# A change to a kernel

A Trainium2 kernel in raw Bass. Each change is traced through the code before it is run; then its result is given, and at the end why.

## The kernel

This version passes the check below.

~~~python
from contextlib import ExitStack
import concourse.bass as bass
from concourse import mybir
F32 = mybir.dt.float32
I32 = mybir.dt.int32
ALU = mybir.AluOpType
ACT = mybir.ActivationFunctionType
P = 128
B, D = 512, 128
FIELDS = 26
VECS = FIELDS + 1
QUAD = 32
TILES = B // P
GROUP = P // QUAD
GROUPS = P // GROUP
STEPS = (VECS + GROUP - 1) // GROUP
COLS = STEPS * GROUP
FILL = 8
FILLS = GROUPS // FILL
N1, N2 = 512, 256
C1, C2 = N1 // P, N2 // P
BLOCKS = [list(range(k, min(k + 4, VECS))) for k in range(0, VECS, 4)]
HALF = 15
HALF_BLOCK = 4
def build(nc, x, ids, tables, w1_pairs, w1_dense, b1, w2, b2, w3, out):
    x_v = x.rearrange("(p t) d -> p t d", t=TILES)
    ids_v = ids.rearrange("(p t) f -> p t f", t=TILES)
    with ExitStack() as ctx:
        def sb(name, shape, dt=F32):
            return ctx.enter_context(nc.sbuf_tensor(name, shape, dt))
        def pb(name, shape):
            return ctx.enter_context(nc.psum_tensor(name, shape, F32))
        def sem(name):
            return ctx.enter_context(nc.semaphore(name))
        ident = sb("ident", [P, P])
        idx = sb("idx", [P, FIELDS], I32)
        rows = sb("rows", [P, VECS, D])
        xt = sb("xt", [D, P, QUAD])
        zt = sb("zt", [P, STEPS, P])
        w1p_sb = sb("w1p_sb", [P, STEPS, N1])
        w1d_sb = sb("w1d_sb", [P, N1])
        w2_sb = sb("w2_sb", [P, C1, N2])
        w3_sb = sb("w3_sb", [P, C2])
        b1_sb = sb("b1_sb", [P, C1])
        b2_sb = sb("b2_sb", [P, C2])
        h1 = sb("h1", [P, C1, P])
        h2 = sb("h2", [P, C2, P])
        y_sb = sb("y_sb", [P, TILES])
        tp = pb("tp", [P, 2, 4, P])
        gram = pb("gram", [P, 2, FILL, P])
        ps1 = pb("ps1", [P, C1, P])
        ps2 = pb("ps2", [P, 4, P])
        s_sp = sem("sp_cleared")
        s_pool = sem("pool_cleared")
        s_zero = sem("ident_zeroed")
        s_ident = sem("ident_ready")
        s_pad = sem("pads_zeroed")
        s_idx = [sem("idx_low_in"), sem("idx_high_in")]
        s_dense = sem("dense_in")
        s_rows = [sem(f"rows_in_{k}") for k in range(len(BLOCKS))]
        s_w1 = sem("w1_in")
        s_w2 = sem("w2_in")
        s_tr = [sem(f"transposed_{k}") for k in range(len(BLOCKS))]
        s_xt = sem("xt_ready")
        s_gram = sem("gram_ready")
        s_za = sem("z_copied_act")
        s_zv = sem("z_copied_dve")
        s_l1 = sem("layer1_ready")
        s_h1 = sem("h1_ready")
        s_l2 = sem("layer2_ready")
        s_h2 = sem("h2_ready")
        s_l3 = sem("layer3_ready")
        s_y = sem("y_ready")
        s_out = sem("out_written")
        block = ctx.enter_context(nc.Block())
        nb = len(BLOCKS)
        gathers = [16 * sum(p > 0 for p in blk) for blk in BLOCKS]
        def z_copies(eng, k, samples, done):
            for s in samples:
                for q in range(GROUP):
                    src = gram[QUAD * s:QUAD * s + QUAD, k % 2, :, s * COLS + q:(s + 1) * COLS:GROUP]
                    dst = zt[QUAD * q:QUAD * q + QUAD, :, GROUP * FILL * k + s:GROUP * FILL * (k + 1):GROUP]
                    dst = dst.rearrange("p j g -> p g j")
                    last = (eng.activation(dst, src, ACT.Copy) if done is s_za else eng.tensor_copy(dst, src))
            last.then_inc(done, 1)
        @block.sync
        def _(sp):
            with sp.Fori(0, TILES) as t:
                for k in range(HALF_BLOCK):
                    sp.wait_ge(s_tr[k], t + 1)
                sp.sem_inc(s_sp, 1)
                sp.dma_start(idx[:, 0:HALF], ids_v[:, bass.ds(t, 1), 0:HALF]).then_inc(s_idx[0], 16)
                sp.dma_start(rows[:, 0, :], x_v[:, bass.ds(t, 1), :]).then_inc(s_dense, 16)
                for k in range(HALF_BLOCK, nb):
                    sp.wait_ge(s_tr[k], t + 1)
                sp.sem_inc(s_sp, 1)
                sp.dma_start(idx[:, HALF:FIELDS], ids_v[:, bass.ds(t, 1), HALF:FIELDS]).then_inc(s_idx[1], 16)
            sp.wait_ge(s_y, TILES + 1)
            sp.dma_start(out.rearrange("(p t) o -> p (t o)", t=TILES), y_sb[:, :]).then_inc(s_out, 16)
            sp.wait_ge(s_out, 16)
        @block.gpsimd
        def _(pool):
            pool.memset(ident[:, :], 0.0).then_inc(s_zero, 1)
            pool.wait_ge(s_zero, 1)
            pool.affine_select(out=ident[:, :], in_=ident[:, :], compare_op=ALU.not_equal, fill=1.0,
                               base=0, pattern=[[-1, P]], channel_multiplier=1).then_inc(s_ident, 1)
            with pool.Fori(0, TILES) as t:
                for k, blk in enumerate(BLOCKS):
                    if k in (0, HALF_BLOCK):
                        pool.wait_ge(s_idx[k // HALF_BLOCK], 16 * t + 16)
                        for m in (range(HALF_BLOCK) if k == 0 else range(HALF_BLOCK, nb)):
                            pool.wait_ge(s_tr[m], t + 1)
                        pool.sem_inc(s_pool, 1)
                    for p in blk:
                        if p > 0:
                            f = p - 1
                            pool.indirect_dma_start(
                                rows[:, p, :], None, tables[f][:, :],
                                bass.IndirectOffsetOnAxis(ap=idx[:, f:f + 1], axis=0),
                            ).then_inc(s_rows[k], 16)
        @block.scalar
        def _(act):
            act.wait_ge(s_idx[0], 16)
            act.sem_inc(s_za, 1)
            act.sem_inc(s_h1, 1)
            act.sem_inc(s_y, 1)
            act.dma_start(w1p_sb[:, :, :], w1_pairs).then_inc(s_w1, 16)
            act.dma_start(w1d_sb[:, :], w1_dense).then_inc(s_w1, 16)
            act.dma_start(w2_sb[:, :, :], w2.rearrange("(c p) n -> p c n", p=P)).then_inc(s_w2, 16)
            act.dma_start(w3_sb[:, :], w3).then_inc(s_w2, 16)
            act.dma_start(b1_sb[:, :], b1).then_inc(s_w2, 16)
            act.dma_start(b2_sb[:, :], b2).then_inc(s_w2, 16)
            act.wait_ge(s_w2, 64)
            with act.Fori(0, TILES) as t:
                act.wait_ge(s_l1, t + 1)
                for k in range(FILLS):
                    act.wait_ge(s_gram, FILLS * t + (k + 2))
                    z_copies(act, k, (0, 1), s_za)
                act.wait_ge(s_l1, t + 2)
                for c in range(C1):
                    act.activation(h1[:, c, :], ps1[:, c, :], ACT.Relu, bias=b1_sb[:, c:c + 1]).then_inc(s_h1, 1)
                act.wait_ge(s_l2, t + 1)
                for c in range(C2):
                    act.activation(h2[:, c, :], ps2[:, c, :], ACT.Relu, bias=b2_sb[:, c:c + 1]).then_inc(s_h2, 1)
                act.wait_ge(s_l3, t + 1)
                act.activation(y_sb[:, bass.ds(t, 1)], ps2[:, C2, 0:1], ACT.Copy).then_inc(s_y, 1)
        @block.vector
        def _(dve):
            dve.sem_inc(s_xt, 1)
            dve.sem_inc(s_zv, 1)
            dve.memset(xt[:, :, VECS:QUAD], 0.0).then_inc(s_pad, 1)
            with dve.Fori(0, TILES) as t:
                dve.wait_ge(s_gram, FILLS * t + 1)
                for k, blk in enumerate(BLOCKS):
                    dve.wait_ge(s_tr[k], t + 2)
                    dve.tensor_copy(xt[:, :, blk[0]:blk[-1] + 1],
                                    tp[:, k % 2, 0:len(blk), :].rearrange("d f b -> d b f")).then_inc(s_xt, 1)
                dve.wait_ge(s_l1, t + 1)
                for k in range(FILLS):
                    dve.wait_ge(s_gram, FILLS * t + (k + 2))
                    z_copies(dve, k, (2, 3), s_zv)
        @block.tensor
        def _(pe):
            for k in range(nb):
                pe.sem_inc(s_tr[k], 1)
            pe.sem_inc(s_gram, 1)
            pe.sem_inc(s_l1, 1)
            pe.wait_ge(s_ident, 1)
            with pe.Fori(0, TILES) as t:
                for k, blk in enumerate(BLOCKS):
                    if k == 0:
                        pe.wait_ge(s_dense, 16 * t + 16)
                    pe.wait_ge(s_rows[k], gathers[k] * t + gathers[k])
                    if k < 2:
                        pe.wait_ge(s_xt, nb * t + 1)
                    else:
                        pe.wait_ge(s_xt, nb * t + k)
                    for i, p in enumerate(blk):
                        last = pe.transpose(tp[:, k % 2, i, :], rows[:, p, :], ident[:, :])
                    last.then_inc(s_tr[k], 1)
                pe.wait_ge(s_xt, nb * t + (nb + 1))
                pe.wait_ge(s_pad, 1)
                for k in range(FILLS):
                    prev = FILLS * t + (1 if k < 2 else k)
                    pe.wait_ge(s_za, prev)
                    pe.wait_ge(s_zv, prev)
                    for g in range(FILL):
                        b0 = (k * FILL + g) * GROUP
                        last = pe.matmul(
                            gram[:, k % 2, g, 0:GROUP * COLS].rearrange("p (s v) -> p s v", s=GROUP),
                            xt[:, b0:b0 + GROUP, :].rearrange("d s v -> d (s v)"),
                            xt[:, b0:b0 + GROUP, 0:COLS], start=True, stop=True)
                    last.then_inc(s_gram, 1)
                pe.wait_ge(s_w1, 32)
                pe.wait_ge(s_h1, C1 * t + 1)
                pe.wait_ge(s_za, FILLS * t + (FILLS + 1))
                pe.wait_ge(s_zv, FILLS * t + (FILLS + 1))
                for c in range(C1):
                    pe.matmul(ps1[:, c, :], w1d_sb[:, c * P:(c + 1) * P], xt[:, :, 0], start=True, stop=False)
                    for j in range(STEPS):
                        last = pe.matmul(ps1[:, c, :], w1p_sb[:, j, c * P:(c + 1) * P], zt[:, j, :],
                                         start=False, stop=j == STEPS - 1)
                last.then_inc(s_l1, 1)
                pe.wait_ge(s_w2, 64)
                pe.wait_ge(s_h1, C1 * t + (C1 + 1))
                pe.wait_ge(s_y, t + 1)
                for c in range(C2):
                    for j in range(C1):
                        last = pe.matmul(ps2[:, c, :], w2_sb[:, j, c * P:(c + 1) * P], h1[:, j, :],
                                         start=j == 0, stop=j == C1 - 1)
                last.then_inc(s_l2, 1)
                pe.wait_ge(s_h2, C2 * t + C2)
                for c in range(C2):
                    last = pe.matmul(ps2[:, C2, 0:1], h2[:, c, :], w3_sb[:, c:c + 1], start=c == 0, stop=c == C2 - 1)
                last.then_inc(s_l3, 1)
def pair_rows():
    feature = [FIELDS] + list(range(FIELDS))
    row = {}
    for i in range(VECS):
        for j in range(i + 1, VECS):
            row[i, j] = len(row)
    nothing = VECS * (VECS - 1) // 2 + D
    out = [[nothing] * STEPS for _ in range(P)]
    for q in range(GROUP):
        for a in range(VECS):
            for j in range(STEPS):
                b = GROUP * j + q
                if a < b < VECS:
                    out[QUAD * q + a][j] = row[min(feature[a], feature[b]), max(feature[a], feature[b])]
    return out
def kernel(**inputs):
    import numpy as np
    import concourse.bacc as bacc
    from concourse.bass_utils import run_bass_kernel_spmd as run
    nc = bacc.Bacc("TRN2", target_bir_lowering=False, num_devices=1)
    arrays = {}
    def give(name, a):
        arrays[name] = np.ascontiguousarray(a)
        return nc.dram_tensor(name, a.shape, mybir.dt.from_np(arrays[name].dtype), kind="ExternalInput").ap()
    w1 = np.asarray(inputs["W_top1"])
    padded = np.concatenate([w1, np.zeros((1, N1), w1.dtype)])
    args = [
        give("x", inputs["r_dense_x"]), give("ids", inputs["ids"]),
        [give(f"tbl_{f}", inputs[f"tbl_{f}"]) for f in range(FIELDS)],
        give("w1_pairs", padded[np.array(pair_rows())]),
        give("w1_dense", w1[-D:]),
        give("b1", np.asarray(inputs["b_top1"]).reshape(C1, P).T),
        give("w2", inputs["W_top2"]),
        give("b2", np.asarray(inputs["b_top2"]).reshape(C2, P).T),
        give("w3", np.asarray(inputs["W_top3"]).reshape(C2, P).T),
    ]
    out = nc.dram_tensor("y", (B, 1), F32, kind="ExternalOutput").ap()
    build(nc, *args, out)
    return run(nc, [arrays], core_ids=[0]).results[0]["y"]
~~~

## The check

Each version is built for the chip and then run in the instruction-level simulator with its race detector on. The run must end, and the outputs must be finite and agree with the reference within bounds. A version can fail by a data race, a semaphore race, a deadlock, NaN or inf, wrong values, a read of memory that it has not written, or a refusal by the build. The simulator fills memory that was never written with NaN and refuses most reads of bytes that still belong to an earlier tile.

## Change 1, to the kernel above

~~~diff
--- before.py
+++ after.py
@@ -2,6 +2,8 @@
 import concourse.bass as bass
 from concourse import mybir
 F32 = mybir.dt.float32
+BF16 = mybir.dt.bfloat16
+F16 = mybir.dt.float16
 I32 = mybir.dt.int32
 ALU = mybir.AluOpType
 ACT = mybir.ActivationFunctionType
@@ -11,18 +13,30 @@
 VECS = FIELDS + 1
 QUAD = 32
 TILES = B // P
+PICKED = [0, 5, 8, 12]
+SMALL = 1000
+ROWS_EACH = 8
+SP_ROWS = SMALL // ROWS_EACH
+PARTS = 3
+GATHERED = [f for f in range(FIELDS) if f not in PICKED]
+K = len(PICKED)
+ORDER = PICKED + [FIELDS] + GATHERED
+EARLY = 16
+E_BLOCKS = [list(range(k, min(k + 4, EARLY))) for k in range(K, EARLY, 4)]
+L_BLOCKS = [list(range(k, min(k + 4, VECS))) for k in range(EARLY, VECS, 4)]
+BLOCKS = E_BLOCKS + L_BLOCKS
+NE, NB = len(E_BLOCKS), len(BLOCKS)
+FIELD_CUT = ORDER[EARLY]
 GROUP = P // QUAD
 GROUPS = P // GROUP
 STEPS = (VECS + GROUP - 1) // GROUP
-COLS = STEPS * GROUP
-FILL = 8
-FILLS = GROUPS // FILL
+E_STEPS = EARLY // GROUP
+FILL = 16
+HALVES = GROUPS // FILL
+FILLS = 2 * HALVES
 N1, N2 = 512, 256
 C1, C2 = N1 // P, N2 // P
-BLOCKS = [list(range(k, min(k + 4, VECS))) for k in range(0, VECS, 4)]
-HALF = 15
-HALF_BLOCK = 4
-def build(nc, x, ids, tables, w1_pairs, w1_dense, b1, w2, b2, w3, out):
+def build(nc, x, ids, picked_ids, picked_tables, tables, w1_pairs, w1_dense, b1, w2, b2, w3, out):
     x_v = x.rearrange("(p t) d -> p t d", t=TILES)
     ids_v = ids.rearrange("(p t) f -> p t f", t=TILES)
     with ExitStack() as ctx:
@@ -32,9 +46,17 @@
             return ctx.enter_context(nc.psum_tensor(name, shape, F32))
         def sem(name):
             return ctx.enter_context(nc.semaphore(name))
+        row_no = sb("row_no", [P, ROWS_EACH])
+        ids_all = sb("ids_all", [P, 2, B], I32)
+        ids_f = sb("ids_f", [P, 2, B], F16)
+        hot = sb("hot", [P, 2, ROWS_EACH, B], BF16)
+        tbl = sb("tbl", [P, 2, ROWS_EACH, D])
+        rest = sb("rest", [P, 2, ROWS_EACH, D])
+        part = sb("part", [P, 2, PARTS, ROWS_EACH, D], BF16)
+        found = sb("found", [D, K, B])
         ident = sb("ident", [P, P])
         idx = sb("idx", [P, FIELDS], I32)
-        rows = sb("rows", [P, VECS, D])
+        rows = sb("rows", [P, VECS - K, D])
         xt = sb("xt", [D, P, QUAD])
         zt = sb("zt", [P, STEPS, P])
         w1p_sb = sb("w1p_sb", [P, STEPS, N1])
@@ -47,21 +69,33 @@
         h2 = sb("h2", [P, C2, P])
         y_sb = sb("y_sb", [P, TILES])
         tp = pb("tp", [P, 2, 4, P])
-        gram = pb("gram", [P, 2, FILL, P])
+        gram = pb("gram", [P, 2, FILL, 64])
         ps1 = pb("ps1", [P, C1, P])
         ps2 = pb("ps2", [P, 4, P])
         s_sp = sem("sp_cleared")
         s_pool = sem("pool_cleared")
         s_zero = sem("ident_zeroed")
         s_ident = sem("ident_ready")
+        s_no = sem("row_no_ready")
         s_pad = sem("pads_zeroed")
+        s_ids = [sem(f"picked_ids_in_{i}") for i in range(2)]
+        s_tbl = [sem(f"picked_table_in_{i}") for i in range(2)]
+        s_idf = sem("ids_converted")
+        s_hi = sem("part_0_ready")
+        s_rest = sem("rest_ready")
+        s_mid = sem("part_1_ready")
+        s_lo = sem("part_2_ready")
+        s_hot = sem("one_hot_ready")
+        s_look = sem("looked_up")
+        s_found = sem("found_copied")
         s_idx = [sem("idx_low_in"), sem("idx_high_in")]
         s_dense = sem("dense_in")
-        s_rows = [sem(f"rows_in_{k}") for k in range(len(BLOCKS))]
+        s_rows = [sem(f"rows_in_{k}") for k in range(NB)]
         s_w1 = sem("w1_in")
         s_w2 = sem("w2_in")
-        s_tr = [sem(f"transposed_{k}") for k in range(len(BLOCKS))]
-        s_xt = sem("xt_ready")
+        s_tr = [sem(f"transposed_{k}") for k in range(NB)]
+        s_xt = sem("xt_blocks_ready")
+        s_xp = sem("xt_picked_ready")
         s_gram = sem("gram_ready")
         s_za = sem("z_copied_act")
         s_zv = sem("z_copied_dve")
@@ -73,69 +107,108 @@
         s_y = sem("y_ready")
         s_out = sem("out_written")
         block = ctx.enter_context(nc.Block())
-        nb = len(BLOCKS)
-        gathers = [16 * sum(p > 0 for p in blk) for blk in BLOCKS]
-        def z_copies(eng, k, samples, done):
+        gathers = [16 * sum(ORDER[p] < FIELDS for p in blk) for blk in BLOCKS]
+        def z_copies(copy, f, samples, done):
+            steps = range(E_STEPS) if f < HALVES else range(E_STEPS, STEPS)
+            cols = GROUP * len(steps)
+            b0 = GROUP * FILL * (f % HALVES)
             for s in samples:
                 for q in range(GROUP):
-                    src = gram[QUAD * s:QUAD * s + QUAD, k % 2, :, s * COLS + q:(s + 1) * COLS:GROUP]
-                    dst = zt[QUAD * q:QUAD * q + QUAD, :, GROUP * FILL * k + s:GROUP * FILL * (k + 1):GROUP]
-                    dst = dst.rearrange("p j g -> p g j")
-                    last = (eng.activation(dst, src, ACT.Copy) if done is s_za else eng.tensor_copy(dst, src))
+                    last = copy(
+                        zt[QUAD * q:QUAD * q + QUAD, steps[0]:steps[-1] + 1,
+                           b0 + s:b0 + GROUP * FILL:GROUP].rearrange("p j g -> p g j"),
+                        gram[QUAD * s:QUAD * s + QUAD, f % 2, :, s * cols + q:(s + 1) * cols:GROUP])
             last.then_inc(done, 1)
         @block.sync
         def _(sp):
-            with sp.Fori(0, TILES) as t:
-                for k in range(HALF_BLOCK):
+            def early_loads(t):
+                sp.dma_start(idx[:, 0:FIELD_CUT], ids_v[:, bass.ds(t, 1), 0:FIELD_CUT]).then_inc(s_idx[0], 16)
+                sp.dma_start(rows[:, 0, :], x_v[:, bass.ds(t, 1), :]).then_inc(s_dense, 16)
+            def late_loads(t):
+                sp.dma_start(idx[:, FIELD_CUT:], ids_v[:, bass.ds(t, 1), FIELD_CUT:]).then_inc(s_idx[1], 16)
+            early_loads(0)
+            late_loads(0)
+            for k in range(K):
+                if k >= 2:
+                    sp.wait_ge(s_hot, k - 1)
+                sp.dma_start(ids_all[:, k % 2, :],
+                             picked_ids[k:k + 1, :].to_broadcast([P, B])).then_inc(s_ids[k % 2], 16)
+                if k >= 2:
+                    sp.wait_ge(s_rest, k - 1)
+                sp.dma_start(tbl[0:SP_ROWS, k % 2],
+                             picked_tables[k].rearrange("(p c) d -> p c d", c=ROWS_EACH)).then_inc(s_tbl[k % 2], 16)
+            sp.dma_start(w1p_sb[:, :, :], w1_pairs).then_inc(s_w1, 16)
+            sp.dma_start(w1d_sb[:, :], w1_dense).then_inc(s_w1, 16)
+            sp.dma_start(w2_sb[:, :, :], w2.rearrange("(c p) n -> p c n", p=P)).then_inc(s_w2, 16)
+            sp.dma_start(w3_sb[:, :], w3).then_inc(s_w2, 16)
+            sp.dma_start(b1_sb[:, :], b1).then_inc(s_w2, 16)
+            sp.dma_start(b2_sb[:, :], b2).then_inc(s_w2, 16)
+            with sp.Fori(1, TILES) as t:
+                for k in range(NE):
                     sp.wait_ge(s_tr[k], t + 1)
                 sp.sem_inc(s_sp, 1)
-                sp.dma_start(idx[:, 0:HALF], ids_v[:, bass.ds(t, 1), 0:HALF]).then_inc(s_idx[0], 16)
-                sp.dma_start(rows[:, 0, :], x_v[:, bass.ds(t, 1), :]).then_inc(s_dense, 16)
-                for k in range(HALF_BLOCK, nb):
+                early_loads(t)
+                for k in range(NE, NB):
                     sp.wait_ge(s_tr[k], t + 1)
                 sp.sem_inc(s_sp, 1)
-                sp.dma_start(idx[:, HALF:FIELDS], ids_v[:, bass.ds(t, 1), HALF:FIELDS]).then_inc(s_idx[1], 16)
+                late_loads(t)
             sp.wait_ge(s_y, TILES + 1)
             sp.dma_start(out.rearrange("(p t) o -> p (t o)", t=TILES), y_sb[:, :]).then_inc(s_out, 16)
             sp.wait_ge(s_out, 16)
         @block.gpsimd
         def _(pool):
+            pool.iota(row_no[:, :], [[1, ROWS_EACH]], base=0, channel_multiplier=ROWS_EACH,
+                      allow_small_or_imprecise_dtypes=True).then_inc(s_no, 1)
             pool.memset(ident[:, :], 0.0).then_inc(s_zero, 1)
             pool.wait_ge(s_zero, 1)
             pool.affine_select(out=ident[:, :], in_=ident[:, :], compare_op=ALU.not_equal, fill=1.0,
                                base=0, pattern=[[-1, P]], channel_multiplier=1).then_inc(s_ident, 1)
             with pool.Fori(0, TILES) as t:
                 for k, blk in enumerate(BLOCKS):
-                    if k in (0, HALF_BLOCK):
-                        pool.wait_ge(s_idx[k // HALF_BLOCK], 16 * t + 16)
-                        for m in (range(HALF_BLOCK) if k == 0 else range(HALF_BLOCK, nb)):
+                    if k in (0, NE):
+                        pool.wait_ge(s_idx[k // NE], 16 * t + 16)
+                        for m in (range(NE) if k == 0 else range(NE, NB)):
                             pool.wait_ge(s_tr[m], t + 1)
                         pool.sem_inc(s_pool, 1)
                     for p in blk:
-                        if p > 0:
-                            f = p - 1
+                        f = ORDER[p]
+                        if f < FIELDS:
                             pool.indirect_dma_start(
-                                rows[:, p, :], None, tables[f][:, :],
+                                rows[:, p - K, :], None, tables[f][:, :],
                                 bass.IndirectOffsetOnAxis(ap=idx[:, f:f + 1], axis=0),
                             ).then_inc(s_rows[k], 16)
         @block.scalar
         def _(act):
-            act.wait_ge(s_idx[0], 16)
+            def copy(dst, src):
+                return act.activation(dst, src, ACT.Copy)
             act.sem_inc(s_za, 1)
             act.sem_inc(s_h1, 1)
             act.sem_inc(s_y, 1)
-            act.dma_start(w1p_sb[:, :, :], w1_pairs).then_inc(s_w1, 16)
-            act.dma_start(w1d_sb[:, :], w1_dense).then_inc(s_w1, 16)
-            act.dma_start(w2_sb[:, :, :], w2.rearrange("(c p) n -> p c n", p=P)).then_inc(s_w2, 16)
-            act.dma_start(w3_sb[:, :], w3).then_inc(s_w2, 16)
-            act.dma_start(b1_sb[:, :], b1).then_inc(s_w2, 16)
-            act.dma_start(b2_sb[:, :], b2).then_inc(s_w2, 16)
+            for k in range(K):
+                i = k % 2
+                act.wait_ge(s_ids[i], 16 * (k // 2 + 1))
+                copy(ids_f[:, i, :], ids_all[:, i, :]).then_inc(s_idf, 1)
+                act.wait_ge(s_tbl[i], 16 * (k // 2 + 1))
+                if k >= 2:
+                    act.wait_ge(s_look, k - 1)
+                copy(part[0:SP_ROWS, i, 0], tbl[0:SP_ROWS, i]).then_inc(s_hi, 1)
+                act.wait_ge(s_rest, k + 1)
+                copy(part[0:SP_ROWS, i, 1], rest[0:SP_ROWS, i]).then_inc(s_mid, 1)
+                if k >= 1:
+                    act.wait_ge(s_look, k)
+                    copy(found[:, k - 1, :], gram[:, (k - 1) % 2, 0:8, :].rearrange("d a b -> d (a b)")).then_inc(s_found, 1)
+            act.wait_ge(s_look, K)
+            copy(found[:, K - 1, :], gram[:, (K - 1) % 2, 0:8, :].rearrange("d a b -> d (a b)")).then_inc(s_found, 1)
+            act.wait_ge(s_found, K)
             act.wait_ge(s_w2, 64)
             with act.Fori(0, TILES) as t:
+                act.wait_ge(s_gram, FILLS * t + 1)
+                copy(xt[:, :, 0:K].rearrange("d b k -> d k b"),
+                     found[:, :, bass.ds(t * P, P)]).then_inc(s_xp, 1)
                 act.wait_ge(s_l1, t + 1)
-                for k in range(FILLS):
-                    act.wait_ge(s_gram, FILLS * t + (k + 2))
-                    z_copies(act, k, (0, 1), s_za)
+                for f in range(FILLS):
+                    act.wait_ge(s_gram, FILLS * t + (f + 2))
+                    z_copies(copy, f, (0, 1), s_za)
                 act.wait_ge(s_l1, t + 2)
                 for c in range(C1):
                     act.activation(h1[:, c, :], ps1[:, c, :], ACT.Relu, bias=b1_sb[:, c:c + 1]).then_inc(s_h1, 1)
@@ -143,65 +216,120 @@
                 for c in range(C2):
                     act.activation(h2[:, c, :], ps2[:, c, :], ACT.Relu, bias=b2_sb[:, c:c + 1]).then_inc(s_h2, 1)
                 act.wait_ge(s_l3, t + 1)
-                act.activation(y_sb[:, bass.ds(t, 1)], ps2[:, C2, 0:1], ACT.Copy).then_inc(s_y, 1)
+                copy(y_sb[:, bass.ds(t, 1)], ps2[:, C2, 0:1]).then_inc(s_y, 1)
         @block.vector
         def _(dve):
             dve.sem_inc(s_xt, 1)
             dve.sem_inc(s_zv, 1)
             dve.memset(xt[:, :, VECS:QUAD], 0.0).then_inc(s_pad, 1)
+            dve.wait_ge(s_no, 1)
+            for k in range(K):
+                i = k % 2
+                dve.wait_ge(s_idf, k + 1)
+                if k >= 2:
+                    dve.wait_ge(s_look, k - 1)
+                for c in range(ROWS_EACH):
+                    last = dve.tensor_scalar(hot[0:SP_ROWS, i, c, :], ids_f[0:SP_ROWS, i, :],
+                                             row_no[0:SP_ROWS, c:c + 1], None, ALU.is_equal)
+                last.then_inc(s_hot, 1)
+                dve.wait_ge(s_hi, k + 1)
+                dve.tensor_tensor(rest[0:SP_ROWS, i], tbl[0:SP_ROWS, i], part[0:SP_ROWS, i, 0],
+                                  ALU.subtract).then_inc(s_rest, 1)
+                dve.wait_ge(s_mid, k + 1)
+                dve.tensor_tensor(part[0:SP_ROWS, i, 2], rest[0:SP_ROWS, i], part[0:SP_ROWS, i, 1],
+                                  ALU.subtract).then_inc(s_lo, 1)
             with dve.Fori(0, TILES) as t:
-                dve.wait_ge(s_gram, FILLS * t + 1)
-                for k, blk in enumerate(BLOCKS):
+                def xt_block(k):
                     dve.wait_ge(s_tr[k], t + 2)
+                    blk = BLOCKS[k]
                     dve.tensor_copy(xt[:, :, blk[0]:blk[-1] + 1],
                                     tp[:, k % 2, 0:len(blk), :].rearrange("d f b -> d b f")).then_inc(s_xt, 1)
+                def z_fill(f):
+                    dve.wait_ge(s_gram, FILLS * t + (f + 2))
+                    z_copies(dve.tensor_copy, f, (2, 3), s_zv)
+                dve.wait_ge(s_gram, FILLS * t + 1)
+                for k in range(NE):
+                    xt_block(k)
                 dve.wait_ge(s_l1, t + 1)
-                for k in range(FILLS):
-                    dve.wait_ge(s_gram, FILLS * t + (k + 2))
-                    z_copies(dve, k, (2, 3), s_zv)
+                for f in range(HALVES):
+                    z_fill(f)
+                for k in range(NE, NB):
+                    xt_block(k)
+                for f in range(HALVES, FILLS):
+                    z_fill(f)
         @block.tensor
         def _(pe):
-            for k in range(nb):
+            for k in range(NB):
                 pe.sem_inc(s_tr[k], 1)
             pe.sem_inc(s_gram, 1)
             pe.sem_inc(s_l1, 1)
+            for k in range(K):
+                i = k % 2
+                pe.wait_ge(s_hot, k + 1)
+                if k >= 2:
+                    pe.wait_ge(s_found, k - 1)
+                for n, ready in enumerate((s_hi, s_mid, s_lo)):
+                    pe.wait_ge(ready, k + 1)
+                    for c in range(ROWS_EACH):
+                        last = pe.matmul(gram[:, i, 0:8, :].rearrange("d a b -> d (a b)"),
+                                         part[0:SP_ROWS, i, n, c, :], hot[0:SP_ROWS, i, c, :],
+                                         start=n == 0 and c == 0, stop=n == PARTS - 1 and c == ROWS_EACH - 1)
+                last.then_inc(s_look, 1)
             pe.wait_ge(s_ident, 1)
+            pe.wait_ge(s_found, K)
+            pe.wait_ge(s_pad, 1)
+            pe.wait_ge(s_w1, 32)
+            pe.wait_ge(s_w2, 64)
             with pe.Fori(0, TILES) as t:
-                for k, blk in enumerate(BLOCKS):
+                def transposes(k):
                     if k == 0:
                         pe.wait_ge(s_dense, 16 * t + 16)
                     pe.wait_ge(s_rows[k], gathers[k] * t + gathers[k])
-                    if k < 2:
-                        pe.wait_ge(s_xt, nb * t + 1)
-                    else:
-                        pe.wait_ge(s_xt, nb * t + k)
-                    for i, p in enumerate(blk):
-                        last = pe.transpose(tp[:, k % 2, i, :], rows[:, p, :], ident[:, :])
+                    pe.wait_ge(s_xt, NB * t + (1 if k < 2 else k))
+                    for i, p in enumerate(BLOCKS[k]):
+                        last = pe.transpose(tp[:, k % 2, i, :], rows[:, p - K, :], ident[:, :])
                     last.then_inc(s_tr[k], 1)
-                pe.wait_ge(s_xt, nb * t + (nb + 1))
-                pe.wait_ge(s_pad, 1)
-                for k in range(FILLS):
-                    prev = FILLS * t + (1 if k < 2 else k)
+                def products(f):
+                    prev = FILLS * t + (1 if f < 2 else f)
                     pe.wait_ge(s_za, prev)
                     pe.wait_ge(s_zv, prev)
+                    v0, v1 = (0, EARLY) if f < HALVES else (EARLY, GROUP * STEPS)
                     for g in range(FILL):
-                        b0 = (k * FILL + g) * GROUP
+                        b0 = ((f % HALVES) * FILL + g) * GROUP
+                        firsts = xt[:, b0:b0 + GROUP, 0:EARLY].unsqueeze(2).broadcast_to(
+                            [D, GROUP, QUAD // EARLY, EARLY]) if f < HALVES else xt[:, b0:b0 + GROUP, :]
                         last = pe.matmul(
-                            gram[:, k % 2, g, 0:GROUP * COLS].rearrange("p (s v) -> p s v", s=GROUP),
-                            xt[:, b0:b0 + GROUP, :].rearrange("d s v -> d (s v)"),
-                            xt[:, b0:b0 + GROUP, 0:COLS], start=True, stop=True)
+                            gram[:, f % 2, g, 0:GROUP * (v1 - v0)].rearrange("p (s v) -> p s v", s=GROUP),
+                            firsts,
+                            xt[:, b0:b0 + GROUP, v0:v1], start=True, stop=True)
                     last.then_inc(s_gram, 1)
-                pe.wait_ge(s_w1, 32)
+                def layer1(steps, first):
+                    for c in range(C1):
+                        if first:
+                            pe.matmul(ps1[:, c, :], w1d_sb[:, c * P:(c + 1) * P], xt[:, :, K],
+                                      start=c == 0, stop=False, skip_group_check=True)
+                        for j in steps:
+                            last = pe.matmul(ps1[:, c, :], w1p_sb[:, j, c * P:(c + 1) * P], zt[:, j, :],
+                                             start=False, stop=j == STEPS - 1, skip_group_check=True)
+                    return last
+                for k in range(NE):
+                    transposes(k)
+                pe.wait_ge(s_xt, NB * t + (NE + 1))
+                pe.wait_ge(s_xp, t + 1)
+                for f in range(HALVES):
+                    products(f)
+                for k in range(NE, NB):
+                    transposes(k)
                 pe.wait_ge(s_h1, C1 * t + 1)
+                pe.wait_ge(s_za, FILLS * t + (HALVES + 1))
+                pe.wait_ge(s_zv, FILLS * t + (HALVES + 1))
+                layer1(range(E_STEPS), True)
+                pe.wait_ge(s_xt, NB * t + (NB + 1))
+                for f in range(HALVES, FILLS):
+                    products(f)
                 pe.wait_ge(s_za, FILLS * t + (FILLS + 1))
                 pe.wait_ge(s_zv, FILLS * t + (FILLS + 1))
-                for c in range(C1):
-                    pe.matmul(ps1[:, c, :], w1d_sb[:, c * P:(c + 1) * P], xt[:, :, 0], start=True, stop=False)
-                    for j in range(STEPS):
-                        last = pe.matmul(ps1[:, c, :], w1p_sb[:, j, c * P:(c + 1) * P], zt[:, j, :],
-                                         start=False, stop=j == STEPS - 1)
-                last.then_inc(s_l1, 1)
-                pe.wait_ge(s_w2, 64)
+                layer1(range(E_STEPS, STEPS), False).then_inc(s_l1, 1)
                 pe.wait_ge(s_h1, C1 * t + (C1 + 1))
                 pe.wait_ge(s_y, t + 1)
                 for c in range(C2):
@@ -214,7 +342,6 @@
                     last = pe.matmul(ps2[:, C2, 0:1], h2[:, c, :], w3_sb[:, c:c + 1], start=c == 0, stop=c == C2 - 1)
                 last.then_inc(s_l3, 1)
 def pair_rows():
-    feature = [FIELDS] + list(range(FIELDS))
     row = {}
     for i in range(VECS):
         for j in range(i + 1, VECS):
@@ -226,7 +353,7 @@
             for j in range(STEPS):
                 b = GROUP * j + q
                 if a < b < VECS:
-                    out[QUAD * q + a][j] = row[min(feature[a], feature[b]), max(feature[a], feature[b])]
+                    out[QUAD * q + a][j] = row[min(ORDER[a], ORDER[b]), max(ORDER[a], ORDER[b])]
     return out
 def kernel(**inputs):
     import numpy as np
@@ -239,9 +366,12 @@
         return nc.dram_tensor(name, a.shape, mybir.dt.from_np(arrays[name].dtype), kind="ExternalInput").ap()
     w1 = np.asarray(inputs["W_top1"])
     padded = np.concatenate([w1, np.zeros((1, N1), w1.dtype)])
+    ids = np.asarray(inputs["ids"])
     args = [
-        give("x", inputs["r_dense_x"]), give("ids", inputs["ids"]),
-        [give(f"tbl_{f}", inputs[f"tbl_{f}"]) for f in range(FIELDS)],
+        give("x", inputs["r_dense_x"]), give("ids", ids),
+        give("picked_ids", ids.reshape(P, TILES, FIELDS)[:, :, PICKED].transpose(2, 1, 0).reshape(K, B)),
+        give("picked_tables", np.stack([np.asarray(inputs[f"tbl_{f}"]) for f in PICKED])),
+        {f: give(f"tbl_{f}", inputs[f"tbl_{f}"]) for f in GATHERED},
         give("w1_pairs", padded[np.array(pair_rows())]),
         give("w1_dense", w1[-D:]),
         give("b1", np.asarray(inputs["b_top1"]).reshape(C1, P).T),
~~~

### Trace

1. The diff, in order.
   - Constants: four fields go first in `ORDER`, `EARLY` = 16, NE = 3, NB = 6, FILL = 16, HALVES = 2, FILLS = 4.
   - New SBUF buffers: `row_no`, `ids_all`, `ids_f`, `hot`, `tbl`, `rest`, `part`, `found`. `rows` shrinks to 23 slots and `gram` becomes [P,2,16,64].
   - New semaphores for the lookups, and `s_xp`.
   - `z_copies`: early steps 0-3, late steps 4-6.
   - SP: tile 0 loads leave the loop, picked loads and weights are added, and the loop starts at 1.
   - Pool: iota and `ORDER` indices.
   - ACT and DVE: prologue that splits tables into three bf16 parts and builds one-hots; `xt[:, :, 0:K]` is copied from `found`.
   - PE: lookup matmuls, split products, split layer 1 with one `start` in `ps1`.
   - Host: `picked_ids`, `picked_tables`, permuted pair rows.

2. Space. PSUM: `tp` 4096 B, `gram` 2·16·64·4 = 8192 B, `ps1` 2048 B, `ps2` 2048 B, which is 16384 B, exactly 8 banks. `gram[:, i, 0:8, :]` is 512 fp32, one bank. SBUF: the new buffers take about 58 KiB and the rest about 55 KiB, far below the limit.

3. Ordering. `ORDER` = 0, 5, 8, 12, 26, then 1, 2, 3, 4, 6, 7, 9, 10, 11, 13, 14 (positions 5-15), then 15..25 (positions 16-26). `FIELD_CUT` = 15. Does an early gather need a late id? The largest early field is 14, so no. Dense is position 4, hence `rows[:, 0, :]` and `xt[:, :, K]`, which match. Gather counts are 3, 4, 4, 4, 4, 3, and `gathers` counts them the same way.

4. SP loop. At t=1 it waits for `s_tr[k] >= 2`: initial 1 plus the tile 0 transpose. That transpose follows the gathers through `s_rows`, so `idx` and `rows` are free. At t=3 the wait is 4 and three tiles have been transposed. Pool's wait of 16 on `s_idx` precedes the next increment through the same chain, so no later increment can meet it early.

5. Lookup buffers. For k=2 SP overwrites `ids_all[:, 0]` after `s_hot >= 1`. DVE reached that after `s_idf >= 1`, hence after ACT's read. It overwrites `tbl[:, 0]` after `s_rest >= 1`, which follows `s_hi`, so both readers have finished. `ids_f` slot 0 is rewritten after the second id DMA, which lies behind `s_hot >= 1`. `part` and `hot` wait for `s_look >= k - 1`, so lookup k-2 has ended. `rest` slot 0 at k=2 follows `s_look >= 1`, and that lookup waited for `s_lo` and `s_mid`.

6. Same-engine read after write on DVE: `rest` is read by the third part's subtraction after `s_mid`, which ACT raises only after `s_rest`. `found` is read by ACT after `act.wait_ge(s_found, K)`. The eight `hot` writes carry one increment on the last; the VectorE queue is strict FIFO, and the reader is PE.

7. Does the prologue deadlock? k=0: ids, idf, hot; hi, rest, mid, lo; look 1. k=1: ACT finishes mid 2, then needs `s_look >= 1`, available. k=2: SP needs hot 1 and rest 1. PE lookup 2 needs `s_found >= 1`, given by ACT at k=1. Lookup 3 needs found 2, given at ACT k=2 after look 2. ACT k=3 needs look 3, whose inputs were produced at k=2. The chain ends with found 4.

8. Lookup values. Table row 8p+c agrees with `row_no` and with `"(p c) d"`. Ids below 1000 are exact in fp16. The three bf16 parts hold roughly the 24 significant bits, and the products with 0 or 1 add in fp32 PSUM. `start` is set once per bank, so the following 23 matmuls accumulate. `picked_ids` is laid out as t·128+p, and `found[:, :, bass.ds(t * P, P)]` reads it that way, matching batch row 4p+t. Whether picked tables have 1000 rows lies in inputs not printed; `SMALL` depends on it.

9. PSUM banks in the prologue. ACT reads `gram` half (k-1)%2 while PE writes half k%2: separate banks. Lookup k reuses its half after `s_found >= k - 1`, i.e. copies 0..k-2. The first products follow `pe.wait_ge(s_found, K)`.

10. Products. Early output is 4·16 = 64 columns per g, late 4·12 = 48, both within 64. The early stationary is [128,4,2,16], 128 columns with a zero step in the middle. The late one is [128,4,32]. Rows 16-31 of an early sample are duplicates of 0-15: do they corrupt layer 1? There b < 16 ≤ a, so `pair_rows` gives the zero row, and the data are finite. Late pads come from the memset and `s_pad`. The broadcast stationary is an ordinary strided free pattern on partition dim 0; the Trainium skill states no rule against it, and the builder's shape test is not printed.

11. `tp` and `xt`. transposes(3) waits for 6t+3, so blocks 0 and 1 are copied; transposes(5) waits for 6t+5, so block 3 is copied. DVE reaches block 3 after z fills 0 and 1, whose products PE issued before any late transpose. No cycle arises. DVE may write `xt[:, :, 16:20]` while PE reads columns 0:16 or column 4: different bytes. ACT's write of columns 0:4 waits for `s_gram >= 4t+1`, after all readers of the previous tile. The dense column's layer 1 read precedes the late products on PE, and matmuls complete in order.

12. `gram` reuse. Fill 2 waits for z counts 4t+2, meaning fill 0 is out; fill 3 for 4t+3. Fills 0 and 1 of tile t+1 wait for 4(t+1)+1, all four out. ACT reads quadrants 0-1 and DVE 2-3, so no bank and quadrant is shared. For f=0, s=3, q=3 the source slice 51:64:4 gives 4 steps; for late 39:48:4 gives 3. The destination gives 16 samples.

13. `zt` and `ps1`. Writers of `zt` wait for `s_l1 >= t+1`. layer1 early waits for 4t+3 (two fills plus the initial one), late for 4t+5. `ps1`: the c=0 dense matmul clears bits for the bank. The c=1..3 dense matmuls then find clear bits in disjoint columns and overwrite, as the Trainium skill's PSUM page describes for groups sharing a bank. Late matmuls find the bits set and add. Other matmuls between go to other banks. The next tile's clear waits for `s_h1 >= 4t+1`.

14. ACT and DVE operands: fp32 scalar column with fp16 input and bf16 output, mixed fp32 and bf16 subtraction, all in SBUF. Reads of PSUM are fp32. Lookups use bf16 on both sides with 125 partitions. GPSIMD touches no PSUM.

15. No race, cycle or wrong index was found. The riskiest new access is layer 1 split across the late products with one clear for four groups; `start=c == 0` with disjoint columns closes it. The early stationary avoids unfinished `xt` columns through `0:EARLY`. The remaining risk is builder acceptance of the broadcast stationary and the unseen table sizes. The forecast is a pass.

Verdict before the run: it passes the check (chance of passing: 80 in 100).

### Result

The version was refused by the build.

~~~text
AssertionError: matmul: the stationary operand (lhsT) lowers to [[4096, 128], [32, 4], [0, 2], [1, 16]], which must be a [K, M] pattern with exactly one free dimension (got 4 dims including the partition dim); slice or rearrange lhsT so its free dims merge (the compiler back end: "RHS AP can only have one free dimension")
  line 383, in kernel: build(nc, *args, out)
  line 260, in build: @block.tensor
  line 320, in _: products(f)
  line 301, in products: last = pe.matmul(
~~~

## Trying a fix

The message refuses the early stationary operand: `[[4096, 128], [32, 4], [0, 2], [1, 16]]` is the partition dimension followed by three free ones, where exactly one is allowed. They come from `firsts`, in which `GROUP` is 4, `QUAD // EARLY` is 2 and `EARLY` is 16. The zero step repeats columns 0:16, so steps 32, 0 and 1 cannot merge. The change set this off by replacing the whole rows of `xt`. Step 10 took the pattern for an ordinary one.

A repair needs 128 evenly spaced columns, 32 per sample, finite in tile 0 too. Whole rows supply that once columns 16 to 31 are zeroed at the start. Waiting for the late blocks would undo the split, and a second padded buffer is unnecessary.

~~~diff
--- before.py
+++ after.py
@@ -222,5 +222,5 @@
             dve.sem_inc(s_xt, 1)
             dve.sem_inc(s_zv, 1)
-            dve.memset(xt[:, :, VECS:QUAD], 0.0).then_inc(s_pad, 1)
+            dve.memset(xt[:, :, EARLY:QUAD], 0.0).then_inc(s_pad, 1)
             dve.wait_ge(s_no, 1)
             for k in range(K):
@@ -297,6 +297,5 @@
                     for g in range(FILL):
                         b0 = ((f % HALVES) * FILL + g) * GROUP
-                        firsts = xt[:, b0:b0 + GROUP, 0:EARLY].unsqueeze(2).broadcast_to(
-                            [D, GROUP, QUAD // EARLY, EARLY]) if f < HALVES else xt[:, b0:b0 + GROUP, :]
+                        firsts = xt[:, b0:b0 + GROUP, :].rearrange("d s v -> d (s v)")
                         last = pe.matmul(
                             gram[:, f % 2, g, 0:GROUP * (v1 - v0)].rearrange("p (s v) -> p s v", s=GROUP),
~~~

Four rows of 32 merge into one run of 128. Early products now also read columns 16 to 31: zeros in tile 0, later the previous tile's values and pads. Those output rows meet zero weights, since a >= 16 > b. DVE writes late columns only after `z_fill(1)` waits for `s_gram` at 4t+3, behind those reads; `s_pad` orders the memset. No space is added. What remains is a fault in layer 1's split that the refusal hid. Chance of passing: 86 in 100.

The patched version passed the check.

The run confirms that the stationary operand now builds, and that zeros or the previous tile's values in columns 16 to 31 leave the outputs within bounds; the patched version was not run on a chip. The patch cures the fault. Layer 1's split, where the try said that a fault remains, showed none in this run. The 128 columns that the try called needed are needed only while one matmul serves four samples: columns 0:16 of a single sample also form one free dim, a form that was not tried. The patch gives up no overlap: DVE already held its late writes until the early products were done. Flattening the late fills' operand was not tested alone, and no other place needs mending.

## Why change 1 failed

Two neighbouring free dims with counts above 1 merge only when the outer step equals the inner step times the inner count: 0 is not 1·16, and 32 is not 0·2. The 128 columns are within the size limit; the rule on free dims, given in the message, decides. Before the change, `.rearrange("d s v -> d (s v)")` over whole rows of `xt` merged `[32, 4]` and `[1, 32]` into `[1, 128]`.

On a chip. The build refuses this version, so no program exists and nothing reaches a chip.

The trace in hindsight. Step 10 went wrong. It called the early stationary "an ordinary strided free pattern on partition dim 0" and left the builder's test open. It wrote the shape `[128,4,2,16]` but did not try to merge the dims, which takes one line.

Step 14 checked dtypes, memories and partition counts, but not the number of free dims in `lhsT`. Step 15 named builder acceptance of this operand as a remaining risk and still forecast a pass.

The printed code gave a hint. The earlier kernel flattened its stationary with `.rearrange("d s v -> d (s v)")`, while the moving operand beside it kept samples and columns as separate dims. The change dropped that flattening. Whole rows can be flattened; a zero step between 32 and 1 cannot.

Step 11 also allowed DVE to write `xt[:, :, 16:20]` while PE reads columns 0:16. The code rules that overlap out, because `z_fill(1)` comes before the late blocks on DVE and waits for both early fills.

The rest of the order in step 11 and the fill counts in step 12 hold, and the patched version rests on them: its early products read late columns that DVE rewrites only after those products are counted.

To carry over. When a change gives a matmul a new stationary access pattern, above all one with `broadcast_to` or a partial slice, write its [step, count] pairs and check that all free dims merge into one; a repeat with step 0 between longer dims does not.
